# A change to a kernel

A Trainium2 kernel in raw Bass. Each change is traced through the code before it is run; then its result is given, and at the end why.

## The inputs

From the reference program:

~~~python
kernel_name = 'mk_adj_resnorm_d2_adj_r2_a782b7'
_drawn_inputs = setup_inputs
def setup_inputs(seed: int=0):
    np.random.seed(seed)
    _w = jnp.asarray
    def _rec_inputs():
        import jax
        import jax.numpy as jnp
        _gk = jax.random.key(seed)
        x = -0.0002928 + 1 * jax.random.normal(jax.random.fold_in(_gk, 1), (2048, 512), jnp.float32)
        _a = jax.random.bernoulli(jax.random.fold_in(_gk, 2), 0.00390625, (2048, 2048))
        _af = _a.astype(jnp.float32)
        adj = _af
        return (x, adj)
    x, adj = _rec_inputs()
    def _L0_gnn_setup():
        import jax, jax.numpy as jnp
        import numpy as np
        N = 2048
        D_IN = 512
        H = 16
        DH = D_IN // H
        ALPHA = 0.2
        MASK_VAL = -65500.0
        key = jax.random.key(seed)
        ks = jax.random.split(key, 7)
        x = jax.random.normal(ks[0], (N, D_IN), dtype=jnp.float32)
        adj = jax.random.randint(ks[1], (N, N), 0, 2).astype(jnp.float32)
        s = 1.0 / np.sqrt(D_IN)
        W_seq = jax.random.normal(ks[2], (D_IN, D_IN), dtype=jnp.float32) * s
        a1 = jax.random.normal(ks[3], (DH,), dtype=jnp.float32) / np.sqrt(DH)
        a2 = jax.random.normal(ks[4], (DH,), dtype=jnp.float32) / np.sqrt(DH)
        W_out = jax.random.normal(ks[5], (D_IN, D_IN), dtype=jnp.float32) * s
        b_out = jax.random.normal(ks[6], (D_IN,), dtype=jnp.float32) * 0.01
        return {'x': x, 'adj': adj, 'W_seq': W_seq, 'a1': a1, 'a2': a2, 'W_out': W_out, 'b_out': b_out}
    _L0_gnn_all = _L0_gnn_setup()
    _L0_gnn_in = {k: v for k, v in _L0_gnn_all.items() if k in ('W_seq', 'a1', 'a2', 'W_out', 'b_out')}
    del _L0_gnn_all
    def _L1_gnn_setup():
        import jax, jax.numpy as jnp
        import numpy as np
        N = 4096
        D = 512
        def adjacent_mat(adj):
            adj = adj + jnp.eye(adj.shape[0], dtype=adj.dtype)
            deg = jnp.sum(adj, axis=1)
            dinv = jnp.where(deg > 0, deg ** (-0.5), 0.0).astype(adj.dtype)
            return dinv[:, None] * adj * dinv[None, :]
        key = jax.random.key(seed)
        k1, k2 = jax.random.split(key)
        x = jax.random.normal(k1, (N, D), dtype=jnp.float32)
        Coefficient2 = 1e-08 * jnp.ones((N, N), dtype=jnp.float32)
        A = jax.random.uniform(k2, (N, N), dtype=jnp.float32)
        return {'x': x, 'Coefficient2': Coefficient2, 'A': A}
    _L1_gnn_all = _L1_gnn_setup()
    _L1_gnn_in = {k: v for k, v in _L1_gnn_all.items() if k in ()}
    del _L1_gnn_all
    return {'x': x, 'adj': adj, 'L0_gnn_W_seq': _L0_gnn_in['W_seq'], 'L0_gnn_a1': _L0_gnn_in['a1'], 'L0_gnn_a2': _L0_gnn_in['a2'], 'L0_gnn_W_out': _L0_gnn_in['W_out'], 'L0_gnn_b_out': _L0_gnn_in['b_out']}
def setup_inputs(seed=0):
    import zlib
    import numpy as np
    out = dict(_drawn_inputs(seed))
    spreads = {}
    factors = {}
    for name, (base, spread) in spreads.items():
        noise = np.random.default_rng([zlib.crc32(name.encode()), seed]).standard_normal(out[name].shape)
        drawn = base * np.exp(spread * noise) if base else spread * noise
        out[name] = jnp.asarray(drawn.astype(out[name].dtype))
    for name, factor in factors.items():
        out[name] = (out[name] * factor).astype(out[name].dtype)
    return out
~~~

## The kernel

This version passes the check below. Parts that the changes do not touch are left out, as marked.

~~~python
import concourse.bass as bass
from concourse import mybir
from contextlib import ExitStack
N, D, H = 2048, 512, 16
P = 128
NB = N // P
KB = D // P
DH = D // H
C = DH + 1
CH = 512
IPB = 2
# ... lines 12 to 17 stand in the diff
NACT0 = 12
NDVE0 = NB - NACT0
LOW = 2.0 ** 11
VSCALE = 64.0
# ... lines 22 to 24 left out
fp16 = mybir.dt.float16
fp8 = mybir.dt.float8e4
u8 = mybir.dt.uint8
# ... lines 28 to 31 left out
AX = mybir.AxisListType
# ... lines 33 to 39 left out
QCUTS = [0, 4, 8, 12, 14, NB]
Q = len(QCUTS) - 1
EARLY = KB - 1
FIRST = 2
TURNS = [[]] * FIRST + [[0], [1, 2], [3, 4], [5], [6], [7, 8], [9, 10], [11, 12], [13, 14], [15]]
TURNED = list(TURNS)
TURNS += [[]] * (NB - len(TURNS))
# ... lines 47 to 53 stand in the diff
        new = have + (len(TURNS[b - 1]) if b else 0)
        waiting += [(r, c) for r in range(new) for c in range(NB // 4) if have <= max(r, 4 * c + 3) < new]
        limit = SPS if b < len(TURNED) else SPS_END
        steps.append((waiting[:limit], new))
        waiting, have = waiting[limit:], new
    return steps, waiting
def beside(b, todo):
    todo, quarters = list(todo), []
    for k in range(KB):
        small = [("adj", TURNS[b][(k * len(TURNS[b]) + m) // KB], (k * len(TURNS[b]) + m) % KB)
                 for m in range(len(TURNS[b]))]
        for _ in range((len(todo) + KB - k - 1) // (KB - k)):
# ... lines 66 to 68 left out
def build(nc, x, x_turned, adj, w_seq, a1, a2, w_out, b_out, out):
    ctx = ExitStack()
    with ctx:
        def sb(name, shape, dt):
            return ctx.enter_context(nc.sbuf_tensor(name, shape, dt))
        def sem(name):
            return ctx.enter_context(nc.semaphore(name))
        K = 1024
        NST = 4
        adjT = sb("adjT", [P, NB, N], u8)
        S8 = sb("S8", [P, NB, N], u8)
# ... lines 80 to 96 stand in the diff
        bmaxp = sb("bmaxp", [P, H], fp32)
        rsum = sb("rsum", [P, NB], fp32)
        empty = sb("empty", [P, NB], fp32)
        full = sb("full", [P, NB], fp32)
        degp = sb("degp", [P, NB, 4], fp32)
        deg = sb("deg", [P, NB], fp32)
        dinv = sb("dinv", [P, NB], fp32)
        stats = sb("stats", [P, 2, 6], fp32)
        mv = sb("mv", [P, 4, 2], fp32)
# ... lines 106 to 115 stand in the diff
            .rearrange("p (s k n) -> p s k n", s=2, k=KB)
        abrow = rows[0:2 * H, 0, :]
        masks = big[:, :].rearrange("p (s b n) -> p s b n", s=2, b=NB)
        z16 = big[:, 0:32 * K].bitcast(fp16).rearrange("p (b s n) -> p b s n", b=NB, s=2)
        r16 = big[:, 32 * K:64 * K].bitcast(fp16).rearrange("p (b s n) -> p b s n", b=NB, s=2)
        WO = big[:, 32 * K:40 * K].bitcast(fp32).rearrange("p (k n) -> p k n", k=KB)
        bias = big[:, 40 * K:42 * K].bitcast(fp32)
        rf = rows[:, :, :].rearrange("p s n -> p (s n)")
# ... lines 124 to 130 stand in the diff
        hid = seq[:, :, :, :].rearrange("p b h c -> p b (h c)")[:, :, 0:D]
        x1 = hid
        s_steps, s_rest = s_schedule()
        s_first = sum(len(todo) for todo, _ in s_steps[:len(TURNED)])
        def s_bank(n):
            return 6 + n % 2 if n < s_first else 2 + (n - s_first) % 6
        pb = [ctx.enter_context(nc.psum_tensor(f"pb{k}", [P, CH], fp32)) for k in range(8)]
        a_dram = nc.dram_tensor("a_rows", (H, N), fp32, kind="Internal").ap()
        w_in = [sem(f"w_in{k}") for k in range(KB)]
# ... lines 140 to 143 left out
        consts = sem("consts")
# ... lines 145 to 160 left out
        s_ok = sem("s_ok")
        abrow_mm = sem("abrow_mm")
        abrow_ok = sem("abrow_ok")
# ... lines 164 to 169 stand in the diff
        scal_ok = sem("scal_ok")
        rows_in = [sem(f"rows_in{k}") for k in range(2)]
        act_masked = sem("act_masked")
        dve_cmp = sem("dve_cmp")
# ... lines 174 to 180 stand in the diff
        banks_free = sem("banks_free")
        fin = sem("fin")
        last_sums = sem("last_sums")
        last_recip = sem("last_recip")
# ... lines 185 to 217 left out
        def times_a(engine, s, done):
            engine.tensor_tensor(wtmp[:, s, :, :].rearrange("p k (h d) -> p (k h) d", d=DH),
                                 W.rearrange("p k (h d) -> p (k h) d", d=DH),
                                 a12[:, s, :].unsqueeze(1).broadcast_to((P, KB * H, DH)),
                                 ALU.mult).then_inc(done, 1)
# ... lines 223 to 225 left out
        def _(sp):
# ... lines 227 to 231 left out
            for k in range(KB):
                sp.dma_start(W[:, k, :], w_seq[k * P:(k + 1) * P, :]).then_inc(w_in[k], 16)
            sp.dma_start(a12[:, 0, :], a1.rearrange("(o d) -> o d", o=1).broadcast_to((P, DH))).then_inc(a12_in, 16)
            sp.dma_start(a12[:, 1, :], a2.rearrange("(o d) -> o d", o=1).broadcast_to((P, DH))).then_inc(a12_in, 16)
            for q in range(1, len(XCUTS) - 1):
                load_x(q)
            for b in range(NB):
# ... lines 239 to 242 left out
                if b == ROWS_OUT:
# ... lines 244 to 247 left out
                    sp.dma_start(rows[:, 0, :], a_dram[0:1, :].broadcast_to((P, N))).then_inc(rows_in[0], 16)
            sp.wait_ge(seq_mm, NB)
            sp.dma_start(rows[:, 1, :], a_dram[1:2, :].broadcast_to((P, N))).then_inc(rows_in[1], 16)
            with sp.Fori(0, (H - 2) // 2) as hp:
                for k in range(2):
                    h = hp * 2 + k
                    sp.wait_ge(masked, hp * (2 * NB) + NB * (k + 1))
                    sp.dma_start(rows[:, k, :], a_dram[bass.ds(h + 2, 1), :].broadcast_to((P, N)))\
                      .then_inc(rows_in[k], 16)
            sp.wait_ge(group_done, NG * H)
            sp.dma_start(WO, w_out.rearrange("(k p) n -> p k n", p=P)).then_inc(wo_in, 16)
            sp.dma_start(bias, b_out.rearrange("(o d) -> o d", o=1).broadcast_to((P, D))).then_inc(bias_in, 16)
            sp.wait_ge(group_done, NG * (H + 1))
# ... lines 261 to 267 left out
            for k in range(2):
                sp.wait_ge(out_done[k], 16 * NB // 2)
        @block.gpsimd
# ... lines 271 to 276 stand in the diff
            for k in range(KB):
                pool.wait_ge(w_in[k], 16)
            pool.wait_ge(a12_in, 32)
            times_a(pool, 0, wmul1)
            def fill(b):
                pool.wait_ge(emp, b + 1)
                pool.wait_ge(adj_in[b % NST], 16 * (b // NST + 1))
                if b >= 2:
                    pool.wait_ge(adj_turned, 4 * (b - 1))
                pool.tensor_scalar(adjm[:, b % 2, :], stage[:, b % NST, :], empty[:, b:b + 1], ONE8,
# ... lines 287 to 314 stand in the diff
                j0, j1 = QCUTS[q], QCUTS[q + 1]
# ... lines 316 to 322 stand in the diff
                pool.wait_ge(xres_in[b % 2], 16 * (b // 2 + 1))
                pool.tensor_scalar(xres[:, b % 2, :], xres[:, b % 2, :], -1.0, 1.0, ALU.add, ALU.mult)\
                    .then_inc(less1, 1)
            less_one(0)
            less_one(1)
            for n in range(2 * NB):
# ... lines 329 to 332 left out
                pool.tensor_scalar(rstd[:, s:s + 1], mv[:, s, 1:2], 1.0, EPS, ALU.mult, ALU.add).then_inc(var_ok, 1)
# ... lines 334 to 336 left out
        def _(act):
            def halve(b):
                act.wait_ge(adj_in[b % NST], 16 * (b // NST + 1))
                act.activation(G8[:, b, :].bitcast(fp8), stage[:, b % NST, :], ACT.Copy, scale=0.5,
                               accum_out=rsum[:, b:b + 1], saturate=False).then_inc(g_ok, 1)
            def adjt_out(b, c):
                act.wait_ge(adj_turned, 4 * b + c + 1)
                act.activation(adjT[:, 4 * c:4 * c + 4, b * P:(b + 1) * P].bitcast(fp8),
                               pb[2 + c][:, :].rearrange("p (j n) -> p j n", j=4),
                               ACT.Copy, saturate=False).then_inc(adjT_act, 1)
            def seq_out(b):
                act.wait_ge(seq_mm, b + 1)
                act.activation(seq[:, b, :, 0:DH], pb[b % 2][:, :].rearrange("p (h d) -> p h d", h=H),
                               ACT.Copy).then_inc(seq_ok, 1)
            for c in range(4):
                act.wait_ge(abrow_mm, c + 1)
                act.activation(abrow[:, c * CH:(c + 1) * CH], pb[4 + c][0:2 * H, :], ACT.Copy).then_inc(abrow_ok, 1)
                if c < AHEAD:
                    halve(c)
            for b in range(FIRST):
                seq_out(b)
# ... lines 358 to 368 stand in the diff
                if b == EXP_AT:
                    act.wait_ge(e_in, 1)
                    act.activation(vv[:, 0, :, :], bcol[:, :, :], ACT.Exp).then_inc(e_ok, 1)
                    act.activation(vv[:, 1, :, :], bcol[:, :, :], ACT.Exp, scale=ALPHA).then_inc(e_ok, 1)
                    act.activation(up[:, :, :], Wt[:, 0, :, 0:H], ACT.Exp, scale=ALPHA - 1.0).then_inc(e_ok, 1)
                for k, small in enumerate(beside(b, s_steps[b][0])):
                    for kind, r, c in small:
                        if kind == "adj" and c % 2 == 0:
                            adjt_out(r, c)
                        if kind == "adj" and c == 2 and r + AHEAD < NB:
# ... lines 379 to 391 left out
            def head(h, n, k, next_rows, last):
                if not last:
                    act.wait_ge(rows_in[(k + 1) % 2], next_rows)
                    act.wait_ge(group_done, n + NG)
                for t in range(NG + LAG):
# ... lines 397 to 403 stand in the diff
            head(H - 2, NG * (H - 2), 0, 16 * (H // 2), False)
            head(H - 1, NG * (H - 1), 1, 0, True)
            def turn(b, count, k0, k1):
# ... lines 407 to 409 left out
                act.activation(hT[:, b % 2, k0:k1, :],
                               pb[b % 2][:, k0 * P:k1 * P].rearrange("p (k n) -> p k n", k=k1 - k0),
                               ACT.Copy).then_inc(hT_ok, 1)
# ... lines 413 to 417 left out
            def z_high(b):
                act.wait_ge(x1_ok, b + 1)
                act.activation(z16[:, b, 0, :], x1[:, b, :], ACT.Copy, scale=dinv[:, b:b + 1]).then_inc(z_hi_ok, 1)
            def lowpart(n, dst):
                act.wait_ge(lo32_ok, n + 1)
                act.activation(dst, t3[:, n % 2, :], ACT.Copy, scale=LOW).then_inc(part_ok, 1)
            for b in range(2):
                turn(b, b + 1, 0, EARLY)
            for b in range(2):
                turn(b, b + 3, EARLY, KB)
            for b in range(NB + 3):
                if b < NB:
                    expo(b)
                if b + 2 < NB:
                    turn(b + 2, b + 5, 0, KB)
# ... lines 433 to 436 left out
            def lowsum(n):
# ... lines 438 to 440 left out
                act.activation(t2[:, n % 2, :], pb[bank_of(n) + 1][:, :], ACT.Copy, scale=1.0 / LOW)\
# ... lines 442 to 448 left out
        def _(dve):
            for k in range(KB):
                dve.wait_ge(w_in[k], 16)
            dve.wait_ge(a12_in, 32)
            times_a(dve, 1, wmul)
            for s, product in ((1, wmul), (0, wmul1)):
                dve.wait_ge(product, 1)
# ... lines 456 to 464 stand in the diff
                dve.scalar_tensor_tensor(G8[:, b, b * P:(b + 1) * P].bitcast(fp8), ident[:, :], 0.5,
                                         G8[:, b, b * P:(b + 1) * P].bitcast(fp8),
                                         ALU.mult, ALU.add, saturate=False).then_inc(g_done, 1)
            for b in range(AHEAD - 1):
                halved(b)
            def maximum():
                ab_v = pb[7][:, :].rearrange("p (b s h) -> p b s h", s=2, h=H)
                dve.wait_ge(ab_mm, 1)
                dve.tensor_copy(up[:, :, :], ab_v[:, :, 0, :]).then_inc(ab_ok, 1)
                dve.tensor_copy(bcol[:, :, :], ab_v[:, :, 1, :]).then_inc(ab_ok, 1)
                dve.wait_ge(ab_ok, 2)
# ... lines 476 to 482 stand in the diff
                dve.tensor_tensor(bcol[:, :, :], bcol[:, :, :], bm, ALU.subtract).then_inc(prep, 1)
                dve.tensor_tensor(Wt[:, 0, :, 0:H], up[:, :, :], bm, ALU.add).then_inc(prep, 1)
                dve.wait_ge(prep, 3)
                dve.tensor_scalar(Wt[:, 0, :, 0:H], Wt[:, 0, :, 0:H], 0.0, None, ALU.max).then_inc(e_in, 1)
            def adjt_out(b, c):
                dve.wait_ge(adj_turned, 4 * b + c + 1)
                dve.tensor_copy(adjT[:, 4 * c:4 * c + 4, b * P:(b + 1) * P].bitcast(fp8),
                                pb[2 + c][:, :].rearrange("p (j n) -> p j n", j=4),
                                saturate=False).then_inc(adjT_dve, 1)
            def s_out(n, r, c, bank):
                dve.wait_ge(s_turned, n + 1)
                dve.scalar_tensor_tensor(S8[:, r, c * CH:(c + 1) * CH].bitcast(fp8), bank[:, :], 1.0,
                                         G8[:, r, c * CH:(c + 1) * CH].bitcast(fp8), ALU.mult, ALU.add,
                                         accum_out=degp[:, r, c:c + 1], saturate=False).then_inc(s_ok, 1)
            def own_compare(slot, t, h):
                dve.tensor_scalar(masks[:, slot, t, :], rows[:, 1 - slot, :], negb[:, t, bass.ds(h, 1)],
                                  ONE8, ALU.is_gt, ALU.mult).then_inc(dve_cmp, 1)
            def cut(slot, t):
                m = masks[:, slot, t, :].bitcast(u32)
                dve.tensor_tensor(m, m, adjT[:, t, :].bitcast(u32), ALU.bitwise_and).then_inc(masked, 1)
            n = own = cuts = 0
            for b in range(FIRST, NB):
                if b == MAX_AT:
                    maximum()
                if b == LESS_AT:
                    less_max()
                if b == SCALE_AT:
                    dve.wait_ge(e_ok, 3)
                    dve.tensor_scalar(vv[:, :, :, :], vv[:, :, :, :], VSCALE * LOW, None, ALU.mult).then_inc(scal_ok, 1)
# ... lines 512 to 514 left out
                for k, small in enumerate(beside(b, todo)):
                    for kind, r, c in small:
                        if kind == "s":
                            s_out(n, r, c, pb[s_bank(n)])
# ... lines 519 to 524 stand in the diff
                    if quarter == 0:
                        dve.wait_ge(rows_in[0], 16)
                        dve.wait_ge(adj_turned, 4 * NB)
# ... lines 528 to 537 left out
            dve.tensor_scalar(full[:, :], empty[:, :], -1.0, 1.0, ALU.mult, ALU.add).then_inc(prep, 1)
            for r, c in s_rest:
                s_out(n, r, c, pb[s_bank(n)])
                n += 1
            dve.wait_ge(s_ok, 4 * NB)
            dve.tensor_reduce(deg[:, :], degp[:, :, :], axis=AX.X, op=ALU.add).then_inc(deg_r, 1)
            dve.sem_inc(banks_free, 8)
            def slot_step(slot, s, h, acts, cmps, nact=NACT):
                own = s < NB - nact
                if own:
                    own_compare(slot, nact + s, h)
                dve.wait_ge(act_masked, acts + (s + 1))
                cut(slot, s)
# ... lines 551 to 611 stand in the diff
                dve.wait_ge(act_masked, t + 1)
                cut(1, t)
            for s in range(NDVE0):
# ... lines 615 to 628 stand in the diff
                for s in range(NG + LAG):
# ... lines 630 to 658 stand in the diff
                dve.tensor_tensor(t1[:, b % 4, :], pb[2 + b % 2][:, :], bias, ALU.add).then_inc(t_ok, 1)
            def stat(n, src):
                dve.wait_ge(mv_ok, n)
# ... lines 662 to 666 left out
            def elu(b):
# ... lines 668 to 670 left out
                dve.scalar_tensor_tensor(e, e, 1.0, xres[:, b % 2, :], ALU.min, ALU.add).then_inc(elu_ok, 1)
                dve.wait_ge(elu_ok, b + 1)
                dve.scalar_tensor_tensor(t, t, 0.0, e, ALU.max, ALU.add).then_inc(res_ok, 1)
                dve.wait_ge(res_ok, b + 1)
                stat(b, t)
            def left_over(n, src, scal, high):
                if n >= 2:
                    dve.wait_ge(part_ok, n - 1)
                dve.scalar_tensor_tensor(t3[:, n % 2, :], src, scal, high, ALU.mult, ALU.subtract)\
                   .then_inc(lo32_ok, 1)
            def norm(b):
                dve.wait_ge(rstd_ok, b + 1)
                dve.tensor_scalar(x1[:, b, :], t1[:, b % 4, :], mv[:, b % 4, 0:1], rstd[:, b % 4:b % 4 + 1],
                                  ALU.subtract, ALU.mult).then_inc(x1_ok, 1)
# ... lines 685 to 699 left out
            def total(n):
                dve.wait_ge(p2_low, n + 1)
                dve.wait_ge(p2_mm, n + 1)
                dve.tensor_tensor(t1[:, n % 4, :], pb[bank_of(n)][:, :], t2[:, n % 2, :], ALU.add)\
                   .then_inc(p2_sum, 1)
                dve.wait_ge(p2_sum, n + 1)
            for b in range(NB):
                total(b)
                dve.tensor_scalar(r16[:, b, 0, :], t1[:, b % 4, :], dinv[:, b:b + 1], None, ALU.mult).then_inc(hi_ok, 1)
                dve.wait_ge(hi_ok, b + 1)
                left_over(NB + b, t1[:, b % 4, :], dinv[:, b:b + 1], r16[:, b, 0, :])
            def scale_out(b):
# ... lines 712 to 715 left out
                dve.tensor_scalar(o_sb[:, b % 2, :], t1[:, n % 4, :], mv[:, n % 4, 0:1],
                                  rstd[:, n % 4:n % 4 + 1], ALU.subtract, ALU.mult).then_inc(o_ok, 1)
            for b in range(NB):
# ... lines 719 to 721 left out
                dve.scalar_tensor_tensor(part, part, full[:, b:b + 1], x1[:, b, :], ALU.mult, ALU.add)\
# ... lines 723 to 727 left out
                dve.scalar_tensor_tensor(t, pb[bank_of(n)][:, :], full[:, b:b + 1], part, ALU.mult, ALU.add)\
# ... lines 729 to 733 left out
        def _(pe):
            i8m = ident8[:, :]
            pe.sem_inc(group_done, NG)
            def project(b, k):
                if k == 0 and b in XCUTS and b < FIRST:
# ... lines 739 to 743 left out
                last = pe.matmul(pb[b % 2][:, :], xT[:, b, k, :], W[:, k, :], start=(k == 0), stop=(k == KB - 1))
                if k == KB - 1:
                    last.then_inc(seq_mm, 1)
            def turn_adj(b, c):
# ... lines 748 to 751 left out
                for j in range(4):
                    jb = 4 * c + j
                    last = pe.matmul(pb[2 + c][:, j * P:(j + 1) * P],
                                     adjm[:, b % 2, jb * P:(jb + 1) * P].bitcast(fp8), i8m,
                                     start=(j == 0), stop=(j == 3), skip_group_check=True)
                last.then_inc(adj_turned, 1)
            def turn_s(n, r, c):
                bank, k = pb[s_bank(n)], n - s_first
# ... lines 760 to 768 left out
                for j in range(4):
                    last = pe.matmul(bank[:, j * P:(j + 1) * P],
                                     G8[:, 4 * c + j, r * P:(r + 1) * P].bitcast(fp8), i8m,
                                     start=(j == 0), stop=(j == 3), skip_group_check=True)
                last.then_inc(s_turned, 1)
            for b in range(FIRST):
                for k in range(KB):
                    project(b, k)
            pe.wait_ge(wab_ok, 2)
            for c in range(4):
                for b in range(4 * c, 4 * c + 4):
                    if b >= FIRST and b in XCUTS:
                        pe.wait_ge(x_in[XCUTS.index(b)], 16)
                for k in range(KB):
# ... lines 783 to 789 stand in the diff
                    pe.wait_ge(abrow_ok, 2)
                if b == TURN_AT:
                    pe.wait_ge(abrow_ok, 4)
                    for j in range(NB):
                        last = pe.matmul(pb[7][:, j * 2 * H:(j + 1) * 2 * H], abrow[:, j * P:(j + 1) * P],
                                         ident[0:2 * H, 0:2 * H], start=True, stop=True)
                    last.then_inc(ab_mm, 1)
                todo, have = s_steps[b]
# ... lines 798 to 806 stand in the diff
                        else:
                            turn_s(n, r, c)
                            n += 1
# ... lines 810 to 813 left out
            pe.wait_ge(adjT_act, 2 * NB)
            pe.wait_ge(adjT_dve, 2 * NB)
            pe.wait_ge(seq_ok, NB)
# ... lines 817 to 847 stand in the diff
                for k in range(k0, k1):
                    last = pe.transpose(pb[b % 2][:, k * P:(k + 1) * P], hid[:, b, k * P:(k + 1) * P], ident[:, :])
                last.then_inc(h_turned, 1)
            def project_out(b, k0, k1):
                for k in range(k0, k1):
                    last = pe.matmul(pb[2 + b % 2][:, :], hT[:, b % 2, k, :], WO[:, k, :],
                                     start=(k == 0), stop=(k == KB - 1))
# ... lines 855 to 868 stand in the diff
            for b in range(NB):
                if 2 <= b + 1 < NB:
                    pe.wait_ge(hT_ok, b + 2)
                    turn_h(b + 1, 0, KB)
# ... lines 873 to 875 left out
                project_out(b, EARLY if b < 2 else 0, KB)
            def term(n, s, jb, left, right):
                b = n % NB
                last = pe.matmul(pb[bank_of(n) + s][:, :], left[:, jb, b * P:(b + 1) * P].bitcast(fp8),
                                 right[:, jb, s, :], start=(jb == 0), stop=(jb == NB - 1))
                if jb == NB - 1:
                    last.then_inc(p2_mm if s == 0 else p2_mm_low, 1)
            def two_products(n, left, right, ready):
                if n >= 3:
                    pe.wait_ge(p2_sum, n - 2)
                for jb in range(NB):
                    pe.wait_ge(part_ok, ready + jb + 1)
                    for m in (n, n + 1):
                        term(m, 1, jb, left, right)
                        term(m, 0, jb, left, right)
            def product(n, left, right):
                if n >= 4:
                    pe.wait_ge(p2_sum, n - 3)
                for s in (1, 0):
                    for jb in range(NB):
                        term(n, s, jb, left, right)
            pe.wait_ge(banks_free, 8 + NG * H)
# ... lines 898 to 905 left out
def kernel(**inputs):
# ... lines 907 to 912 left out
    for name in _INS:
        a = _np.ascontiguousarray(inputs[name])
        arrays[f"in_{name}"] = a
        args.append(nc.dram_tensor(f"in_{name}", a.shape, _mybir.dt.from_np(a.dtype), kind="ExternalInput").ap())
    out = nc.dram_tensor("out_0", (N, D), fp32, kind="ExternalOutput").ap()
    turned = _np.ascontiguousarray(arrays["in_x"].reshape(NB, P, KB, P).transpose(3, 0, 2, 1)).reshape(P, NB, D)
    arrays["in_x_turned"] = turned
    args.insert(1, nc.dram_tensor("in_x_turned", turned.shape, fp32, kind="ExternalInput").ap())
# ... lines 921 to 923 left out
~~~

## The check

Each version is built for the chip and then run in the instruction-level simulator with its race detector on. The run must end, and the outputs must be finite and agree with the reference within bounds. A version can fail by a data race, a semaphore race, a deadlock, NaN or inf, wrong values, a read of memory that it has not written, or a refusal by the build. The simulator fills memory that was never written with NaN and refuses most reads of bytes that still belong to an earlier tile.

## Change 1, to the kernel above

~~~diff
--- before.py
+++ after.py
@@ -12,6 +12,7 @@
 NG = NB // IPB
 VC = 2 * C
 GC = 2 * VC
+GN = 3 * VC
 LAG = 5
 NACT = 11
 NDVE = NB - NACT
@@ -47,7 +48,7 @@
 ROWS_OUT = 8
 XCUTS = [0, 1, 2, 4, 8, 12, NB]
 TURN_AT, MAX_AT, LESS_AT, EXP_AT, SCALE_AT = FIRST + 1, FIRST + 1, FIRST + 3, FIRST + 3, FIRST + 4
-MAX_FILL = 3
+TOP_AT = FIRST + 2
 def s_schedule():
     waiting, steps, have = [], [], 0
     for b in range(NB):
@@ -80,17 +81,15 @@
         big = sb("big", [P, 64 * K], u8)
         seq = sb("seq", [P, NB, H, C], fp32)
         rows = sb("rows", [P, 2, N], fp32)
-        vals = sb("vals", [P, 2, NB, 3 * VC], fp16)
-        R = sb("R", [P, NB, 2, C], fp32)
-        Nm = sb("Nm", [P, NB, C], fp32)
+        store = sb("store", [P, 3 * NB * GC], fp16)
+        R = sb("R", [P, NB, 3, C], fp32)
         Wt = sb("Wt", [P, 2, NB, C], fp32)
         up = sb("up", [P, NB, H], fp32)
-        bcol = sb("bcol", [P, NB, H], fp32)
         negb = sb("negb", [P, NB, H], fp32)
         vv = sb("vv", [P, 2, NB, H], fp32)
         ident = sb("ident", [P, P], fp32)
         ident8 = sb("ident8", [P, P], fp8)
-        low = sb("low", [P, 2, IPB, 2, C], fp32)
+        low = sb("low", [P, 2, IPB, 3, C], fp32)
         recip = sb("recip", [P, NB], fp32)
         chalf = sb("chalf", [P, NB], fp32)
         bmax = sb("bmax", [P, H], fp32)
@@ -106,10 +105,15 @@
         rstd = sb("rstd", [P, 4], fp32)
         G8 = big[:, 0:32 * K].rearrange("p (b n) -> p b n", b=NB)
         stage = big[:, 32 * K:64 * K].bitcast(fp32).rearrange("p (s n) -> p s n", s=NST)
-        spare = vals[:, 1, :, :].rearrange("p b c -> p (b c)")
-        adjm = spare[:, 0:N].bitcast(u8).rearrange("p (s n) -> p s n", s=2)
-        wab = spare[:, N:N + 256].bitcast(fp32).rearrange("p (k n) -> p k n", k=KB)
-        a12 = spare[:, N + 256:N + 384].bitcast(fp32).rearrange("p (s n) -> p s n", s=2)
+        vals = store[:, 0:2 * NB * GC].rearrange("p (s b c) -> p s b c", s=2, b=NB)
+        adjv = store[:, 2 * NB * GC:3 * NB * GC].rearrange("p (b c) -> p b c", b=NB)
+        adjm = store[:, NB * GC:NB * GC + N].bitcast(u8).rearrange("p (s n) -> p s n", s=2)
+        spare = R[:, :, :, :].rearrange("p b s c -> p (b s c)")
+        wab = spare[:, 0:KB * 2 * H].rearrange("p (k n) -> p k n", k=KB)
+        a12 = spare[:, 128:192].rearrange("p (s n) -> p s n", s=2)
+        ones16 = spare[0:H, 192:192 + P]
+        top = spare[0:H, 320:321 + H]
+        bcol = spare[:, 512:512 + NB * H].rearrange("p (b h) -> p b h", b=NB)
         xT = seq[:, :, :, :].rearrange("p b h c -> p b (h c)")[:, :, 0:D].rearrange("p b (k i) -> p b k i", k=KB)
         W = rows[:, 1, :].rearrange("p (k n) -> p k n", k=KB)
         wtmp = S8[:, 0:NB // 2, :].rearrange("p b n -> p (b n)").bitcast(fp32)\
@@ -124,7 +128,7 @@
         t1 = rf[:, 0:2048].rearrange("p (s n) -> p s n", s=4)
         t2 = rf[:, 2048:3072].rearrange("p (s n) -> p s n", s=2)
         t3 = rf[:, 3072:4096].rearrange("p (s n) -> p s n", s=2)
-        vf = vals[:, :, :, :].rearrange("p s b c -> p (s b c)")[:, 0:6 * K].bitcast(fp32)
+        vf = store[:, 0:6 * K].bitcast(fp32)
         hT = vf[:, 0:1024].rearrange("p (s k n) -> p s k n", s=2, k=KB)
         xres = vf[:, 1024:2048].rearrange("p (s n) -> p s n", s=2)
         o_sb = vf[:, 2048:3072].rearrange("p (s n) -> p s n", s=2)
@@ -164,6 +168,9 @@
         arow_out = sem("arow_out")
         prep = sem("prep")
         bmax_p = sem("bmax_p")
+        top_turned = sem("top_turned")
+        top_ok = sem("top_ok")
+        top_mm = sem("top_mm")
         bmax_ok = sem("bmax_ok")
         e_in = sem("e_in")
         e_ok = sem("e_ok")
@@ -174,7 +181,7 @@
         masked = sem("masked")
         built = sem("built")
         val_step = sem("val_step")
-        vals1_ok = sem("vals1_ok")
+        adjv_ok = sem("adjv_ok")
         vals_ok = sem("vals_ok")
         group_done = sem("group_done")
         low_ok = sem("low_ok")
@@ -271,6 +278,7 @@
         def _(pool):
             pool.memset(ident[:, :], 0.0).then_inc(consts, 1)
             pool.memset(chalf[:, :], -0.5).then_inc(consts, 1)
+            pool.memset(ones16, 1.0).then_inc(consts, 1)
             pool.wait_ge(consts, 1)
             pool.affine_select(out=ident[:, :], in_=ident[:, :], compare_op=ALU.not_equal, fill=1.0,
                                base=0, pattern=[[-1, P]], channel_multiplier=1).then_inc(consts, 1)
@@ -287,28 +295,25 @@
                                    ALU.add, ALU.mult).then_inc(adjm_ok, 1)
             for b in range(NB):
                 fill(b)
-                if b == MAX_FILL:
-                    pool.wait_ge(bmax_p, 1)
-                    pool.partition_all_reduce(bmax[:, :], bmaxp[:, :], P, bass.bass_isa.ReduceOp.max)\
-                        .then_inc(bmax_ok, 1)
             def first_values(before, j0, j1, final):
                 n, nb = before, j1 - j0
-                w, t, dst = Wt[:, 0, j0:j1, :], Wt[:, 1, j0:j1, :], vals[:, 0, j0:j1, :]
-                for kind, c0 in ((1, 2 * VC), (0, 0)):
+                w, t = Wt[:, 0, j0:j1, :], Wt[:, 1, j0:j1, :]
+                for kind, h, dst in ((1, 0, adjv[:, j0:j1, 0:VC]), (1, 1, adjv[:, j0:j1, VC:GC]),
+                                     (0, 0, vals[:, 0, j0:j1, 0:VC])):
                     pool.wait_ge(built, n)
-                    pool.tensor_tensor(w, seq[:, j0:j1, 0, :], vv[:, kind, j0:j1, 0:1].broadcast_to((P, nb, C)),
+                    pool.tensor_tensor(w, seq[:, j0:j1, h, :], vv[:, kind, j0:j1, h:h + 1].broadcast_to((P, nb, C)),
                                        ALU.mult).then_inc(built, 1)
                     pool.wait_ge(built, n + 1)
-                    pool.tensor_scalar(dst[:, :, c0:c0 + C], w, 1.0 / LOW, None, ALU.mult).then_inc(built, 1)
+                    pool.tensor_scalar(dst[:, :, 0:C], w, 1.0 / LOW, None, ALU.mult).then_inc(built, 1)
                     pool.wait_ge(built, n + 2)
-                    pool.tensor_scalar(t, dst[:, :, c0:c0 + C], LOW, None, ALU.mult).then_inc(built, 1)
+                    pool.tensor_scalar(t, dst[:, :, 0:C], LOW, None, ALU.mult).then_inc(built, 1)
                     pool.wait_ge(built, n + 3)
-                    pool.tensor_tensor(dst[:, :, c0 + C:c0 + VC], w, t, ALU.subtract).then_inc(built, 1)
+                    pool.tensor_tensor(dst[:, :, C:VC], w, t, ALU.subtract).then_inc(built, 1)
                     n += 4
                 pool.wait_ge(built, n)
                 if final:
-                    pool.sem_inc(vals1_ok, 1)
-                pool.tensor_scalar(dst[:, :, VC:2 * VC], dst[:, :, 2 * VC:3 * VC], -1.0, None, ALU.mult)\
+                    pool.sem_inc(adjv_ok, 1)
+                pool.tensor_scalar(vals[:, 0, j0:j1, VC:GC], adjv[:, j0:j1, 0:VC], -1.0, None, ALU.mult)\
                     .then_inc(vals_ok if final else built, 1)
             pool.wait_ge(scal_ok, 1)
             for q in range(Q):
@@ -316,7 +321,7 @@
                 pool.wait_ge(seq_ok, j1)
                 pool.memset(seq[:, j0:j1, :, DH:C], 1.0).then_inc(ones_in, 1)
                 pool.wait_ge(ones_in, q + 1)
-                first_values(9 * q, j0, j1, q == Q - 1)
+                first_values(13 * q, j0, j1, q == Q - 1)
             pool.wait_ge(deg_r, 1)
             pool.tensor_tensor(dinv[:, :], deg[:, :], chalf[:, :], ALU.pow).then_inc(deg_ok, 1)
             def less_one(b):
@@ -358,11 +363,11 @@
             def compare(slot, t, h):
                 act.activation(masks[:, slot, t, :].bitcast(i8), rows[:, 1 - slot, :], ACT.Sign,
                                bias=negb[:, t, bass.ds(h, 1)], scale=-1.0).then_inc(act_masked, 1)
-            def lows(n, g):
+            def lows(n, g, parts):
                 act.wait_ge(group_done, n + (NG + 1))
                 act.wait_ge(banks_free, n + 7)
-                act.activation(low[:, g % 2], pb[g][:, 0:IPB * GC].rearrange(
-                    "p (i k s c) -> p i k s c", i=IPB, k=2, s=2)[:, :, :, 1, :], ACT.Copy,
+                act.activation(low[:, g % 2, :, 0:parts, :], pb[g][:, 0:IPB * GN].rearrange(
+                    "p (i k s c) -> p i k s c", i=IPB, k=3, s=2)[:, :, 0:parts, 1, :], ACT.Copy,
                     scale=1.0 / LOW).then_inc(low_ok, 1)
             compared = 0
             for b in range(FIRST, NB):
@@ -397,7 +402,7 @@
                     if t < NACT and not last:
                         compare(k, t, h + 1)
                     if t >= LAG:
-                        lows(n + (t - LAG), t - LAG)
+                        lows(n + (t - LAG), t - LAG, 3 - k)
             with act.Fori(0, H // 2 - 1) as hp:
                 head(hp * 2, hp * (2 * NG), 0, hp * 16 + 16, False)
                 head(hp * 2 + 1, hp * (2 * NG) + NG, 1, hp * 16 + 32, False)
@@ -456,9 +461,9 @@
                 dve.tensor_reduce(wab[:, :, s * H:(s + 1) * H],
                                   wtmp[:, s, :, :].rearrange("p k (h d) -> p k h d", d=DH),
                                   axis=AX.X, op=ALU.add).then_inc(wab_ok, 1)
-            dve.wait_ge(consts, 3)
+            dve.wait_ge(consts, 4)
             dve.tensor_copy(ident8[:, :], ident[:, :], saturate=False).then_inc(consts, 1)
-            dve.wait_ge(consts, 4)
+            dve.wait_ge(consts, 5)
             def halved(b):
                 dve.wait_ge(g_ok, b + 1)
                 dve.tensor_scalar(empty[:, b:b + 1], rsum[:, b:b + 1], 0.0, None, ALU.is_equal).then_inc(emp, 1)
@@ -476,7 +481,14 @@
                 dve.tensor_reduce(bmaxp[:, :], bcol[:, :, :].rearrange("p b h -> p h b"), axis=AX.X,
                                   op=ALU.max).then_inc(bmax_p, 1)
                 dve.tensor_scalar(negb[:, :, :], bcol[:, :, :], -1.0, None, ALU.mult).then_inc(prep, 1)
+            def top_of():
+                dve.wait_ge(top_turned, 1)
+                dve.tensor_reduce(top[:, 0:1], pb[6][0:H, 0:P], axis=AX.X, op=ALU.max).then_inc(top_ok, 1)
+                dve.wait_ge(top_ok, 1)
+                dve.tensor_scalar(top[:, 1:1 + H], ident[0:H, 0:H], top[:, 0:1], None, ALU.mult).then_inc(top_ok, 1)
             def less_max():
+                dve.wait_ge(top_mm, 1)
+                dve.tensor_copy(bmax[:, :], pb[6][:, P:P + H]).then_inc(bmax_ok, 1)
                 dve.wait_ge(bmax_ok, 1)
                 bm = bmax[:, :].unsqueeze(1).broadcast_to((P, NB, H))
                 dve.wait_ge(prep, 1)
@@ -519,6 +531,8 @@
                             n += 1
                         elif c % 2:
                             adjt_out(r, c)
+                            if b == TOP_AT and (k, c) == (0, 1):
+                                top_of()
                             if c == 3 and r + AHEAD - 1 < NB:
                                 halved(r + AHEAD - 1)
                     quarter = (b - len(TURNED)) * KB + k
@@ -551,61 +565,70 @@
                 if own:
                     dve.wait_ge(dve_cmp, cmps + (s + 1))
                     cut(slot, nact + s)
-            def take(n, g):
+            def take(n, g, parts):
                 dve.wait_ge(low_ok, n + 1)
-                hi = pb[g][:, 0:IPB * GC].rearrange("p (i k s c) -> p i k s c", i=IPB, k=2, s=2)[:, :, :, 0, :]
-                dve.tensor_tensor(R[:, IPB * g:IPB * (g + 1), :, :], hi, low[:, g % 2], ALU.add)\
+                hi = pb[g][:, 0:IPB * GN].rearrange("p (i k s c) -> p i k s c", i=IPB, k=3, s=2)[:, :, 0:parts, 0, :]
+                dve.tensor_tensor(R[:, IPB * g:IPB * (g + 1), 0:parts, :], hi, low[:, g % 2, :, 0:parts, :], ALU.add)\
                    .then_inc(banks_free, 1)
-            def weighted(kind, h):
-                dve.tensor_tensor(Wt[:, kind], seq[:, :, bass.ds(h, 1), :],
+            def weighted(w, kind, h):
+                dve.tensor_tensor(Wt[:, w], seq[:, :, bass.ds(h, 1), :],
                                   vv[:, kind, :, bass.ds(h, 1)].broadcast_to((P, NB, C)),
                                   ALU.mult).then_inc(val_step, 1)
-            def high(kind, slot, c0, steps):
+            def high(w, dst, steps):
                 dve.wait_ge(val_step, steps)
-                dve.tensor_scalar(vals[:, slot, :, c0:c0 + C], Wt[:, kind], 1.0 / LOW, None,
+                dve.tensor_scalar(dst[:, :, 0:C], Wt[:, w], 1.0 / LOW, None, ALU.mult).then_inc(val_step, 1)
+            def rest(w, dst, steps, done):
+                dve.wait_ge(val_step, steps)
+                dve.scalar_tensor_tensor(dst[:, :, C:VC], dst[:, :, 0:C], -LOW, Wt[:, w], ALU.mult, ALU.add)\
+                   .then_inc(done, 1)
+            def negated(slot):
+                dve.tensor_scalar(vals[:, slot, :, VC:GC], adjv[:, :, slot * VC:(slot + 1) * VC], -1.0, None,
                                   ALU.mult).then_inc(val_step, 1)
-            def rest(kind, slot, c0, steps, done):
-                dve.wait_ge(val_step, steps)
-                dve.scalar_tensor_tensor(vals[:, slot, :, c0 + C:c0 + VC], vals[:, slot, :, c0:c0 + C], -LOW,
-                                         Wt[:, kind], ALU.mult, ALU.add).then_inc(done, 1)
-            def negated(slot, steps):
-                dve.wait_ge(vals1_ok, steps)
-                dve.tensor_scalar(vals[:, slot, :, VC:2 * VC], vals[:, slot, :, 2 * VC:3 * VC], -1.0, None,
-                                  ALU.mult).then_inc(vals_ok, 1)
-            def scaled(h, groups):
+            def merged(groups):
                 dve.wait_ge(banks_free, groups)
+                dve.tensor_tensor(R[:, :, 1, :], R[:, :, 1, :], R[:, :, 2, :], ALU.add).then_inc(fin, 1)
+            def scaled(h):
                 dve.tensor_tensor(R[:, :, 1, :], R[:, :, 1, :],
                                   up[:, :, bass.ds(h, 1)].broadcast_to((P, NB, C)), ALU.mult).then_inc(fin, 1)
             def joined(before):
-                dve.wait_ge(fin, before + 1)
-                dve.tensor_tensor(Nm[:, :, :], R[:, :, 0, :], R[:, :, 1, :], ALU.add).then_inc(fin, 1)
+                dve.wait_ge(fin, before)
+                dve.tensor_tensor(R[:, :, 0, :], R[:, :, 0, :], R[:, :, 1, :], ALU.add).then_inc(fin, 1)
             def inverse(before):
-                dve.wait_ge(fin, before + 2)
-                dve.reciprocal(recip[:, :], Nm[:, :, DH]).then_inc(fin, 1)
+                dve.wait_ge(fin, before)
+                dve.reciprocal(recip[:, :], R[:, :, 0, DH]).then_inc(fin, 1)
             def divided(h, before):
-                dve.wait_ge(fin, before + 3)
-                dve.tensor_tensor(hid[:, :, bass.ds(h * DH, DH)], Nm[:, :, 0:DH],
+                dve.wait_ge(fin, before)
+                dve.tensor_tensor(hid[:, :, bass.ds(h * DH, DH)], R[:, :, 0, 0:DH],
                                   recip[:, :].unsqueeze(2).broadcast_to((P, NB, DH)), ALU.mult).then_inc(fin, 1)
-            def values(h, slot, steps, made):
-                weighted(1, h)
-                weighted(0, h)
-                high(1, slot, 2 * VC, steps + 1)
-                high(0, slot, 0, steps + 2)
-                rest(1, slot, 2 * VC, steps + 3, vals1_ok)
-                rest(0, slot, 0, steps + 4, val_step)
-                negated(slot, made)
-            def finish_and_values(h, groups, before, slot, steps, made):
-                scaled(h - 1, groups)
-                weighted(1, h + 1)
-                joined(before)
-                weighted(0, h + 1)
-                inverse(before)
-                high(1, slot, 2 * VC, steps + 1)
-                high(0, slot, 0, steps + 2)
-                divided(h - 1, before)
-                rest(1, slot, 2 * VC, steps + 3, vals1_ok)
-                rest(0, slot, 0, steps + 4, val_step)
-                negated(slot, made)
+            def before_even(h, groups, done, steps):
+                dve.wait_ge(banks_free, groups)
+                scaled(h - 1)
+                weighted(1, 1, h + 1)
+                joined(done + 1)
+                weighted(0, 1, h + 2)
+                inverse(done + 2)
+                high(1, adjv[:, :, 0:VC], steps + 1)
+                high(0, adjv[:, :, VC:GC], steps + 2)
+                divided(h - 1, done + 3)
+                rest(1, adjv[:, :, 0:VC], steps + 3, val_step)
+                rest(0, adjv[:, :, VC:GC], steps + 4, adjv_ok)
+                dve.wait_ge(val_step, steps + 5)
+                weighted(1, 0, h + 1)
+                negated(0)
+                high(1, vals[:, 0, :, 0:VC], steps + 6)
+                rest(1, vals[:, 0, :, 0:VC], steps + 8, vals_ok)
+            def before_odd(h, groups, done, steps, pairs):
+                merged(groups)
+                weighted(0, 0, h + 1)
+                dve.wait_ge(fin, done + 1)
+                scaled(h - 1)
+                dve.wait_ge(adjv_ok, pairs)
+                negated(1)
+                joined(done + 2)
+                high(0, vals[:, 1, :, 0:VC], steps + 1)
+                inverse(done + 3)
+                rest(0, vals[:, 1, :, 0:VC], steps + 3, vals_ok)
+                divided(h - 1, done + 4)
             for s in range(own, NDVE0):
                 own_compare(1, NACT0 + s, 0)
             for t in range(cuts, NACT0):
@@ -615,14 +638,15 @@
                 dve.wait_ge(dve_cmp, s + 1)
                 cut(1, NACT0 + s)
             def last_step(g):
-                if g == 0:
-                    dve.wait_ge(fin, 4 * (H - 1))
                 blocks = slice(IPB * g, IPB * (g + 1))
                 dve.wait_ge(banks_free, 8 + NG * (H - 1) + g + 1)
+                dve.tensor_tensor(R[:, blocks, 1, :], R[:, blocks, 1, :], R[:, blocks, 2, :], ALU.add)\
+                   .then_inc(last_sums, 1)
+                dve.wait_ge(last_sums, 3 * g + 1)
                 dve.tensor_tensor(R[:, blocks, 1, :], R[:, blocks, 1, :],
                                   up[:, blocks, H - 1:H].broadcast_to((P, IPB, C)), ALU.mult).then_inc(last_sums, 1)
-                dve.wait_ge(last_sums, 2 * g + 1)
-                dve.tensor_tensor(Nm[:, blocks, :], R[:, blocks, 0, :], R[:, blocks, 1, :], ALU.add)\
+                dve.wait_ge(last_sums, 3 * g + 2)
+                dve.tensor_tensor(R[:, blocks, 0, :], R[:, blocks, 0, :], R[:, blocks, 1, :], ALU.add)\
                    .then_inc(last_sums, 1)
             def head(h, n, k, next_rows, acts, cmps):
                 dve.wait_ge(rows_in[(k + 1) % 2], next_rows)
@@ -630,29 +654,37 @@
                     if s < NACT:
                         slot_step(k, s, h + 1, acts, cmps)
                     if s >= LAG:
-                        take(n + (s - LAG), s - LAG)
+                        take(n + (s - LAG), s - LAG, 3 - k)
             dve.wait_ge(vals_ok, 1)
             dve.wait_ge(group_done, NG)
-            values(1, 1, 0, 2)
+            weighted(0, 0, 1)
+            dve.wait_ge(adjv_ok, 1)
+            negated(1)
+            high(0, vals[:, 1, :, 0:VC], 1)
+            rest(0, vals[:, 1, :, 0:VC], 3, vals_ok)
             head(0, 0, 0, 16, NACT0, NDVE0)
             with dve.Fori(0, H // 2 - 1) as hp:
                 for k, h0 in ((1, 1), (0, 2)):
                     dve.wait_ge(group_done, hp * (2 * NG) + NG * (h0 + 1))
-                    finish_and_values(hp * 2 + h0, hp * (2 * NG) + (8 + NG * h0), hp * 8 + 4 * (h0 - 1), 1 - k,
-                                      hp * 10 + 5 * h0, hp * 2 + (h0 + 2))
+                    if k:
+                        before_even(hp * 2 + h0, hp * (2 * NG) + (8 + NG * h0), hp * 9, hp * 11 + 3)
+                    else:
+                        before_odd(hp * 2 + h0, hp * (2 * NG) + (8 + NG * h0), hp * 9 + 4, hp * 11 + 11, hp + 2)
                     head(hp * 2 + h0, hp * (2 * NG) + NG * h0, k, hp * 16 + 16 * (1 + (h0 + 1) // 2),
                          hp * (2 * NACT) + (NACT0 + NACT * h0), hp * (2 * NDVE) + (NDVE0 + NDVE * h0))
-            scaled(H - 2, 8 + NG * (H - 1))
-            joined(4 * (H - 2))
-            inverse(4 * (H - 2))
-            divided(H - 2, 4 * (H - 2))
+            dve.wait_ge(banks_free, 8 + NG * (H - 1))
+            scaled(H - 2)
+            joined(9 * (H // 2 - 1) + 1)
+            inverse(9 * (H // 2 - 1) + 2)
+            divided(H - 2, 9 * (H // 2 - 1) + 3)
+            dve.wait_ge(fin, 9 * (H // 2) - 5)
             for g in range(NG):
-                take(NG * (H - 1) + g, g)
+                take(NG * (H - 1) + g, g, 2)
                 last_step(g)
-            dve.wait_ge(last_sums, 2 * NG)
-            dve.reciprocal(recip[:, :], Nm[:, :, DH]).then_inc(last_recip, 1)
+            dve.wait_ge(last_sums, 3 * NG)
+            dve.reciprocal(recip[:, :], R[:, :, 0, DH]).then_inc(last_recip, 1)
             dve.wait_ge(last_recip, 1)
-            dve.tensor_tensor(hid[:, :, (H - 1) * DH:H * DH], Nm[:, :, 0:DH],
+            dve.tensor_tensor(hid[:, :, (H - 1) * DH:H * DH], R[:, :, 0, 0:DH],
                               recip[:, :].unsqueeze(2).broadcast_to((P, NB, DH)), ALU.mult).then_inc(last_ok, 1)
             def lin(b):
                 dve.wait_ge(o_mm, b + 1)
@@ -783,7 +815,7 @@
                     last = pe.matmul(pb[4 + c][0:2 * H, :], wab[:, k, :], xT[:, 4 * c:4 * c + 4, k, :],
                                      start=(k == 0), stop=(k == KB - 1))
                 last.then_inc(abrow_mm, 1)
-            pe.wait_ge(consts, 4)
+            pe.wait_ge(consts, 5)
             n = 0
             for b in range(FIRST, NB):
                 if b == FIRST:
@@ -798,9 +830,18 @@
                 if todo:
                     pe.wait_ge(g_done, have)
                     pe.wait_ge(ab_ok, 2)
+                if b == LESS_AT:
+                    pe.wait_ge(bmax_ok, 1)
                 quarters = beside(b, todo)
                 for k in range(KB):
                     project(b, k)
+                    if b == TOP_AT and k == 0:
+                        pe.wait_ge(bmax_p, 1)
+                        pe.transpose(pb[6][0:H, 0:P], bmaxp[:, :], ident[:, :]).then_inc(top_turned, 1)
+                    if b == TOP_AT and k == KB - 1:
+                        pe.wait_ge(top_ok, 2)
+                        pe.matmul(pb[6][:, P:P + H], ones16, top[:, 1:1 + H], start=True, stop=True)\
+                          .then_inc(top_mm, 1)
                     for kind, r, c in quarters[k]:
                         if kind == "adj":
                             turn_adj(r, c)
@@ -817,31 +858,37 @@
             def gate(bank, clear):
                 pe.matmul(bank[:, CH - 1:CH], adjT[:, 0, 0:2 * P].bitcast(fp16), adjT[:, 0, 0:2].bitcast(fp16),
                           start=clear, stop=True, skip_group_check=True)
-            def head(n, k, hn, tiles):
-                slot = 1 - k
-                pe.wait_ge(vals1_ok, hn)
+            def every_head(n, pairs):
+                pe.wait_ge(adjv_ok, pairs)
                 for g in range(NG):
                     pe.wait_ge(banks_free, n + (g + 1))
                     gate(pb[g], True)
                     for i in range(IPB):
                         ib = IPB * g + i
                         for jb in range(NB):
-                            pe.matmul(pb[g][:, i * GC + VC:(i + 1) * GC],
+                            pe.matmul(pb[g][:, i * GN + VC:(i + 1) * GN],
                                       adjT[:, jb, ib * P:(ib + 1) * P].bitcast(fp8),
-                                      vals[:, k, jb, GC:GC + VC], start=False, stop=False, skip_group_check=True)
+                                      adjv[:, jb, :], start=False, stop=False, skip_group_check=True)
+            def head(n, k, hn, tiles):
+                slot = 1 - k
                 pe.wait_ge(vals_ok, hn)
                 pe.wait_ge(masked, tiles)
-                gate(pb[0], False)
+                if k == 0:
+                    gate(pb[0], False)
                 for g in range(NG):
+                    if k == 1:
+                        pe.wait_ge(banks_free, n + (g + 1))
+                        gate(pb[g], True)
                     for i in range(IPB):
                         ib = IPB * g + i
                         for jb in range(NB):
-                            last = pe.matmul(pb[g][:, i * GC:(i + 1) * GC],
+                            last = pe.matmul(pb[g][:, i * GN:i * GN + GC],
                                              masks[:, slot, jb, ib * P:(ib + 1) * P].bitcast(fp8),
-                                             vals[:, k, jb, 0:GC], start=False, stop=(jb == NB - 1),
+                                             vals[:, k, jb, :], start=False, stop=(jb == NB - 1),
                                              skip_group_check=True)
                     last.then_inc(group_done, 1)
             with pe.Fori(0, H // 2) as hp:
+                every_head(hp * (2 * NG), hp + 1)
                 head(hp * (2 * NG), 0, hp * 2 + 1, hp * (2 * NB) + NB)
                 head(hp * (2 * NG) + NG, 1, hp * 2 + 2, hp * (2 * NB) + 2 * NB)
             def turn_h(b, k0, k1):
@@ -855,14 +902,14 @@
                 if k1 == KB:
                     last.then_inc(o_mm, 1)
             pe.wait_ge(banks_free, 8 + NG * (H - 1) + 4)
-            pe.wait_ge(fin, 4 * (EARLY * P // DH))
+            pe.wait_ge(fin, 9 * (EARLY * P // DH) // 2)
             for b in range(2):
                 turn_h(b, 0, EARLY)
             pe.wait_ge(wo_in, 16)
             for b in range(2):
                 pe.wait_ge(hT_ok, b + 1)
                 project_out(b, 0, EARLY)
-            pe.wait_ge(fin, 4 * (H - 1))
+            pe.wait_ge(fin, 9 * (H // 2) - 5)
             pe.wait_ge(last_ok, 1)
             for b in range(2):
                 turn_h(b, EARLY, KB)
~~~

### Trace

1. Hunks in order.
- Constants: GN = 3·VC added. MAX_FILL goes, TOP_AT = FIRST+2 = 4 arrives.
- Buffers: `store` replaces `vals`. R grows to 3 parts, Nm and bcol lose their own space, `low` gets 3 parts. wab, a12, ones16, top and bcol become views of R; adjm and vf become views of store.
- Semaphores: top_turned, top_ok and top_mm added; vals1_ok becomes adjv_ok.
- Pool: a third early memset, no partition_all_reduce, `first_values` with 13 steps.
- ACT: `lows` takes `parts`.
- DVE: consts thresholds, top_of, take, the value and finish functions, last_step.
- PE: transpose and matmul into pb[6], every_head, odd heads gated per bank, fin thresholds.

2. Sizes: C=33, VC=66, GC=132, GN=198. store is 3·16·132 = 6336 fp16, the same as the old 2·16·198. R is 16·3·33 = 1584 fp32, equal to old R plus Nm. bcol frees 1024 B and low adds 528 B, so the total shrinks. A bank uses 2·198 = 396 columns, below gate column 511.

3. Overlays. vals slot 0 is fp16 0..2112, slot 1 is 2112..4224, adjv is 4224..6336. adjm is 2112..4160, inside slot 1. Pool's first values write slot 0 and adjv only. DVE writes slot 1 after `dve.wait_ge(adj_turned, 4 * NB)`, so PE has finished with adjm. In R: wab 0..128, a12 128..192, ones16 192..320, top 320..337, bcol 512..768; all disjoint. The first head's takes overwrite them: PE's wab reads end before the heads, DVE waited on wmul1 for Pool's a12 read, on top_mm for ones16 and top, and on `e_ok, 3` for ACT's bcol reads. No live bytes are overwritten.

4. consts. Pool gives three memsets plus affine_select, so 4; DVE waits 4 and adds the fifth, and PE waits 5, which covers ones16. Pool's `wait_ge(consts, 1)` is first met by the ident memset, since each Q7 core takes its queue in order and the memsets are issued ident first.

5. The maximum. TURNS[4] = [3, 4], so at b=4 quarter k=0 holds (3,0),(3,1), and `(k, c) == (0, 1)` fires once. PE order: project(4,0), wait bmax_p, transpose to pb[6][0:16, 0:128], then turns (3,0),(3,1). DVE does adjt_out(3,1), then waits top_turned, already issued by PE. PE at k=3 waits `top_ok, 2`. Does any cycle exist? DVE's maximum at b=3 needs only ab_mm, which PE issues at b=3. less_max at b=5 needs top_mm from PE's b=4. PE's `bmax_ok` wait at b=5 needs DVE to finish the b=4 items, all of whose turns PE has issued. It closes.

6. pb[6] ownership. abrow chunk c=2 used pb[6]; `pe.wait_ge(abrow_ok, 4)` at b=3 covers ACT's copy. The first S turns (n < s_first) use banks 6 and 7; s_schedule gives none until new=5, that is b=5 (max(r,3) must be below new: 1 at b=3, 3 at b=4). PE waits bmax_ok there first. The second PE write waits until DVE has read the transpose. No collision on this bank.

7. Value of bmax: ones16 [16,128] transposed times diag(top) [16,16] gives top[n] on every partition. ident times the per-partition top[:,0:1] is read after `top_ok, 1`. The same bm is subtracted from bcol and added to up, so a rounding there cancels to that size.

8. built: 3 kinds × 4 = 12 plus one negation = 13 except on the last q, matching `13 * q`. adjv holds kind 1 for heads 0 and 1; vals slot 0 holds kind 0 of head 0 and the negated kind 1.

9. val_step. Before the loop: weighted 1, negated 2, high 3; rest waits 3. before_even at hp=0, steps=3: weighted 4 and 5, highs wait 4 and 5 and give 6 and 7, rest(1) waits 6 and gives 8, rest(0) waits 7 and gives adjv_ok. The wait for 8 precedes the overwrite of Wt[1]; weighted 9, negated 10, high waits 9 and gives 11, rest waits 11. before_odd, steps=11: 12, 13, high waits 12 and gives 14, rest waits 14. Next hp starts at 14 = 11+3; this holds to hp=6. Heads read are at most h+2 = 13+2 = 15.

10. Other counts. vals_ok: Pool 1, DVE 2, then 3 and 4 at hp=0, fitting PE's hp*2+1 and +2. adjv_ok: Pool 1, before_even 2, fitting `hp + 1` on PE and `hp + 2` in before_odd. rest(1) precedes rest(0) on VectorE, which the Trainium skill's PSUM page calls strict FIFO; the later wait for steps+5 covers the local reader, and PE's adjv read has rest(0)'s increment behind rest(1) in that queue.

11. fin: four for even, five for odd. hp=0: even waits 1,2,3; odd starts at 4 and waits 5,6,7,8, ending at 9. After seven trips 63; head 14 waits 64,65,66 and ends at 67 = 9·8−5. PE's early wait is 9·12//2 = 54, the end of head 11. Both match.

12. Reuse of R. joined now writes R[:, :, 0] and divided reads it as the last operation of before_odd; can the next take overwrite it early? Five own_compare operations (NB−NACT = 5) follow and each is awaited through dve_cmp before s reaches LAG=5, in the strict FIFO. In before_even, the val_step wait on rest(1) comes after divided. Before the last takes an explicit fin 67 stands.

13. Reuse of adjv and vals slot 0. before_even at hp=0 runs after group_done 16, with initial 8: head 0's matmuls, hence every_head's, are complete. before_odd waits 24, so head 1 has left slot 1.

14. PSUM arithmetic. every_head waits banks_free, gates with start=True, and writes columns 66..198 and 264..396. The even mask matmuls write 0..132 and 198..330 with start=False: the has_written rule of the Trainium skill's PSUM page makes the first VC overwrite and the second accumulate. Odd heads wait banks_free again and gate with a clear; only parts 0 and 1 are written and read. Part 2 rests in R[:, :, 2] until merged; odd takes do not touch it. ACT and DVE both use 3−k.

15. Operands: hi with parts=2 has three free dimensions (198, 66, 1), within the 3-D pattern, and one PSUM input. last_sums goes 3 per group with waits 3g+1, 3g+2 and 3·NG.

16. hid overlay: divided(h−1) writes columns below 32h, while seq head h starts at 33h; later reads are of h+1 and h+2. The tail's vf: hT lies in slot 0 (last used by head 14); SP's group_done wait for all heads is printed, though the xres load lines are left out.

17. The riskiest new access is the in-place R[:, :, 0] against the next take; the awaited own_compares in the strict FIFO close it. The change is expected to pass.

Verdict before the run: it passes the check (chance of passing: 89 in 100).

### Result

The version passed the check. It also gave the right result on a Trainium2 chip.

## Why change 1 passed

A near version failed with a data race:

~~~text
RaceCondition: Single-core race (core 0)
WRITE(Wt) without proper synchronization with prior op READ(Wt) which is DVE instruction #207, but this WRITE is only synchronized with DVE instructions through #205.
Prior Instruction I-1831 : DVE TensorScalarPtr wait:S[val_step]>=R[DVE_tmp_1828] out=[dt.float16@store_set+4257:[[6336, 128], [132, 16], [1, 33]]] in=[dt.float16@store_set+4224:[[6336, 128], [132, 16], [1, 33]], -2048, dt.float32@Wt_set+528:[[1056, 128], [1, 528]]] op0=AluOpType.mult reverse0=False op1=AluOpType.add reverse1=False apply_transpose=False is_tensor_scalar_addr=False is_scalar_tensor_tensor=True is_tensor_tensor_scan=False negate_second_output=False  update:S[val_step]++1
[cut]
~~~

From that version to this one:

~~~diff
--- before.py
+++ after.py
@@ -613,6 +613,6 @@
                 rest(1, adjv[:, :, 0:VC], steps + 3, val_step)
                 rest(0, adjv[:, :, VC:GC], steps + 4, adjv_ok)
+                dve.wait_ge(val_step, steps + 5)
                 weighted(1, 0, h + 1)
-                dve.wait_ge(val_step, steps + 5)
                 negated(0)
                 high(1, vals[:, 0, :, 0:VC], steps + 6)
@@ -639,6 +639,4 @@
                 cut(1, NACT0 + s)
             def last_step(g):
-                if g == 0:
-                    dve.wait_ge(fin, 9 * (H // 2) - 5)
                 blocks = slice(IPB * g, IPB * (g + 1))
                 dve.wait_ge(banks_free, 8 + NG * (H - 1) + g + 1)
@@ -680,4 +678,5 @@
             inverse(9 * (H // 2 - 1) + 2)
             divided(H - 2, 9 * (H // 2 - 1) + 3)
+            dve.wait_ge(fin, 9 * (H // 2) - 5)
             for g in range(NG):
                 take(NG * (H - 1) + g, g, 2)
~~~

The narrowest place is the reuse of `Wt` in `before_even`. `weighted(1, 0, h + 1)` writes `Wt[:, 1]`, which `rest(1, adjv[:, :, 0:VC], steps + 3, val_step)` has just read. Between them, `dve.wait_ge(val_step, steps + 5)` keeps the write back. With `steps` = 3 the weights make `val_step` 4 and 5, the highs 6 and 7, and `rest(1)` makes it 8, the value awaited.

The near version issues `weighted` before that wait. Its message names the prior reader exactly: output `store_set+4257` is adjv's start 4224 plus C = 33, and input `Wt_set+528` is `Wt[:, 1]`. The message as shown does not print the writing instruction, but in the near version only `weighted(1, 0, h + 1)` writes `Wt` between `rest(1)` and the wait for `steps + 5`; every later DVE write of `Wt` stands behind that wait. Hunk 1 moves the wait ahead of this write. Hunks 2 and 3 move the `fin` wait ahead of the first of the last takes, which write `R`; the message does not concern it. The last wait then in force is `rest(0)`'s for `steps + 4`, met by `high(0)`. This fits "only synchronized with DVE instructions through #205": `high(0)`, `divided`, `rest(1)` make 205, 206, 207 if numbered in code order.

The rule behind the message: for two VectorE instructions like these, a write over the earlier one's input needs a semaphore wait that covers that reader, or an explicit drain between the two. Same-engine waits are often required. The Trainium skill's VectorE page measures only stale read-after-write, not this direction.

The trace in hindsight. The forecast was right. Step 9 decided it: "The wait for 8 precedes the overwrite of Wt[1]" is the order whose reversal raced. Step 17 ranked the in-place `R[:, :, 0]` as the riskiest access instead; the near run failed on `Wt`, which step 9 had already closed. Recounts agree: `val_step` reaches 14 after one trip, `fin` 63 after seven trips and 67 at the end, and `built` 13 per pass except the last. Step 16 named the left-out xres loads. Steps 10 and 12 rest partly on VectorE's FIFO order. The run settles their doubts in the simulator, and the chip result was right.

To carry over. When a kernel reuses one half of a scratch buffer for a third product on the same engine, count the semaphore to the last reader of that half and check that the wait stands before the new write, not after it.
